# A change to a kernel

A Trainium2 kernel in raw Bass. Each change is traced through the code before it is run; then its result is given, and at the end why.

## The inputs

From the reference program:

~~~python
kernel_name = 'mk_adaln_ffn_d2_seqx_r4_a31d63'
~~~

The reference program's inputs, by name, type and shape:

~~~text
x: float32 [32, 64, 1024]
itok_B_0_15: int32 [32]
L0_cond_weights: float32 [16, 64, 64]
L0_ffn_w12: float32 [2048, 1024]
L0_ffn_b12: float32 [2048]
L0_ffn_w3: float32 [1024, 1024]
L0_ffn_b3: float32 [1024]
L1_cond_W: float32 [1024, 1024]
L1_cond_lora_A: float32 [16, 1024, 16]
L1_cond_lora_B: float32 [16, 16, 1024]
L1_ffn_W_org: float32 [1024, 1024]
L1_ffn_lora_down: float32 [8, 1024, 64]
L1_ffn_lora_up: float32 [8, 64, 1024]
L1_ffn_lora_keys: float32 [8, 128]
L1_ffn_Wq: float32 [128, 1024]
~~~

## The kernel

This version passes the check below. Parts that the changes do not touch are left out, as marked.

~~~python
from contextlib import ExitStack
import concourse.bass as bass
from concourse import mybir
from concourse.alu_op_type import AluOpType as ALU
F32 = mybir.dt.float32
F32R = mybir.dt.float32r
I32 = mybir.dt.int32
ACT = mybir.ActivationFunctionType
AX_X = mybir.AxisListType.X
P = 128
B, S, D = 32, 64, 1024
K = D // P
HALVES = 2
TOK = B * S // HALVES
TN = 512
TILES = TOK // TN
BT = TN // S
BH = TOK // S
PAIRS = BH // 2
RANK = 16
E, ER = 8, 64
KE = E * ER // P
NCOND = 16
COND = 0
UPGATE = COND + PAIRS
DOWN = UPGATE + 2 * K
LORA_A = DOWN + K
LINEAR = LORA_A + TILES
EXPERT_IN = LINEAR + K
FINAL = EXPERT_IN + KE
UNITS = FINAL + K + K // 2
USES = UNITS // 2
LOADS = USES - 1
BANK_USES = [22, 22, 21, 21, 2, 2]
FULLS = [22, 4, 21, 0, 1]
USE_UPGATE, USE_DOWN, USE_LINEAR, USE_EXPERT = 0, 8, 12, 16
USE_FINAL = [18, 18, 17, 17]
EXPERT_BANK = [0, 2, 4, 0]
EXPERT_USE = [16, 16, 1, 17]
EXPERT_FILL = [17, 17, 1, 18]
FINAL_FILL = [19, 1, 18]
KEY = 128
SCORE_SCALE = 1.0 / (S * KEY ** 0.5)
USE_XR = 0
def build(nc, x_pairs, x_t, idx, cond_w, w_upgate, b_upgate, w_down, b_down,
          w_linear, lora_a, lora_b, w_org, exp_in, exp_out, keys_t, wq_t, out_t):
    with ExitStack() as ctx:
        def sb(name, shape, dt=F32):
            return ctx.enter_context(nc.sbuf_tensor(name, shape, dt))
        def sem(name):
            return ctx.enter_context(nc.semaphore(name))
        even_hi, even_lo = sb("even_hi", [P, K, TOK], F32R), sb("even_lo", [P, K, TOK], F32R)
        odd_hi, odd_lo = sb("odd_hi", [P, K, TOK], F32R), sb("odd_lo", [P, K, TOK], F32R)
        inner = sb("inner", [P, 2, KE, TOK], F32R)
        g_hi, g_lo = inner[:, 0], inner[:, 1]
        xr = inner[:, :, 0]
        bs = inner[:, :, 1, 0:2 * TILES * P].rearrange("p h (s t m) -> p h s t m", s=2, t=TILES)
        w_hi, w_lo = sb("w_hi", [P, 2, K, P], F32R), sb("w_lo", [P, 2, K, P], F32R)
        w_raw = sb("w_raw", [P, 2, K * P])
        gathered = sb("gathered", [P, TILES, D])
        mix = sb("mix", [P, PAIRS, 2, P], F32R)
        work = sb("work", [P, 4, TN])
        idx_sb = sb("idx_sb", [1, B + BH], I32)
        b_up_sb = sb("b_up_sb", [P, 2 * K])
        b_dn_sb = sb("b_dn_sb", [P, K])
        keys_sb = sb("keys_sb", [P, E])
        mask = sb("mask", [P, BT])
        ident = sb("ident", [BH, BH])
        y_sum = sb("y_sum", [P, K, BH])
        q_sb = sb("q_sb", [P, BH])
        smax, sbias = sb("smax", [BH, 1]), sb("sbias", [BH, 1])
        ssum, sinv = sb("ssum", [BH, 1]), sb("sinv", [BH, 1])
        sexp = sb("sexp", [BH, E])
        coef_rows = sb("coef_rows", [BH, E, ER])
        coef = sb("coef", [P, KE, BH])
        banks = ctx.enter_context(nc.psum_tensor("banks", [P, 8, TN], F32))
        mixed = [banks[:, 4:8, :].rearrange("p a (c m) -> p (a c) m", m=2 * P),
                 banks[:, 0:4, :].rearrange("p a (c m) -> p (a c) m", m=2 * P)]
        h_sum = [work[:, 2 * j:2 * j + 2, :].rearrange("p a (c m) -> p (a c) m", m=P) for j in range(2)]
        router = banks[:, 7, :]
        small_loaded = sem("small_loaded")
        idx_loaded = sem("idx_loaded")
        mix_zeroed = sem("mix_zeroed")
        consts_made = sem("consts_made")
        raw_loaded = [sem(f"raw_loaded{s}") for s in range(2)]
        a_gathered = [sem(f"a_gathered{s}") for s in range(2)]
        w_hi_done = [sem(f"w_hi_done{s}") for s in range(2)]
        w_ready = [sem(f"w_ready{s}") for s in range(2)]
        unit_done = [sem(f"unit_done{s}") for s in range(2)]
        cond_gathered = sem("cond_gathered")
        cond_begun = sem("cond_begun")
        mix_hi_done = sem("mix_hi_done")
        mix_ready = sem("mix_ready")
        b_gathered = sem("b_gathered")
        b_hi_done = sem("b_hi_done")
        b_split = sem("b_split")
        wq_loaded = sem("wq_loaded")
        mixed_copied = sem("mixed_copied")
        h_hi_done = sem("h_hi_done")
        h_ready = [sem(f"h_ready{j}") for j in range(2)]
        mixed_free = [sem(f"mixed_free{j}") for j in range(2)]
        bank_full = [sem(f"bank_full{b}") for b in range(5)]
        bank_free = [sem(f"bank_free{b}") for b in range(6)]
# ... lines 104 to 125 left out
        stored = [sem(f"stored{b}") for b in range(4)]
        passed = sem("passed")
        FIRST = 1
        def start_from_one(eng, semaphores):
            for semaphore in semaphores:
                eng.sem_inc(semaphore, FIRST)
        def wait_alone(eng, semaphore, count):
            eng.wait_ge(semaphore, count)
            eng.sem_inc(passed, 1)
        def use(h, u):
            return h * USES + u
        def load_count(h, pair, gather_seen):
            return h * LOADS + pair + 1 - gather_seen
        def tok(t):
            return slice(t * TN, (t + 1) * TN)
        def wait_group(eng, h, b, s, fills, pair):
            if b % 2 == 0:
                eng.wait_ge(bank_full[b], h * FULLS[b] + fills)
            else:
                eng.wait_ge(unit_done[s], FIRST + use(h, pair) + 1)
        def in_order(unit):
            return unit.rearrange("p k m -> p (k m)")
        def as_gathered(raw):
            return raw.rearrange("p (b k r) -> p b k r", k=K, r=RANK)
        def of_gather(unit):
            return unit.rearrange("p k (b r) -> p b k r", r=RANK)
        def chunk(buf, k, t):
            return buf[:, bass.ds(k, 1), tok(t)].rearrange("p a n -> p (a n)")
        def gather_mixing(eng, half, js, semaphore):
            with eng.Fori(0, PAIRS) as pair:
                for j in js:
                    v = eng.value_load(idx_sb[0:1, bass.ds(half * BH + pair * 2 + j, 1)],
                                       min_val=0, max_val=NCOND - 1)
                    eng.dma_start(gathered[j * S:(j + 1) * S, 0, bass.ds(pair * S, S)],
                                  cond_w[v]).then_inc(semaphore, 16)
        def sync_engine(sp):
            sp.dma_start(idx_sb[:, 0:B], idx).then_inc(idx_loaded, 16)
            sp.dma_start(idx_sb[:, B:B + BH], idx[:, 0:BH]).then_inc(idx_loaded, 16)
            def load(h, pair, s, src, seen):
                sp.wait_ge(w_ready[s], FIRST + use(h, pair))
                sp.dma_start(w_raw[:, s, :], src).then_inc(raw_loaded[s], 16)
            def half(h):
                with sp.Fori(0, PAIRS // 2) as i:
                    for s in range(2):
                        load(h, COND // 2 + i, s, x_pairs[h * PAIRS + i * 2 + s], 0)
                with sp.Fori(0, K) as m:
                    for s in range(2):
                        load(h, UPGATE // 2 + m, s, w_upgate[m * 2 + s], 0)
                with sp.Fori(0, K // 2) as i:
                    for s in range(2):
                        load(h, DOWN // 2 + i, s, w_down[i * 2 + s], 0)
                sp.wait_ge(idx_loaded, 32)
                for t in range(TILES):
                    wait_alone(sp, w_ready[t], FIRST + use(h, LORA_A // 2))
                    with sp.Fori(0, BT) as b:
                        v = sp.value_load(idx_sb[0:1, bass.ds(h * BH + t * BT + b, 1)],
                                          min_val=0, max_val=NCOND - 1)
                        sp.dma_start(w_raw[:, t, bass.ds(b * P, P)], lora_a[v]).then_inc(a_gathered[t], 16)
                with sp.Fori(0, K // 2) as i:
                    for s in range(2):
                        load(h, LINEAR // 2 + i, s, w_linear[i * 2 + s], 1)
                for s in range(2):
                    load(h, EXPERT_IN // 2, s, exp_in[s], 1)
                sp.wait_ge(b_split, FIRST + (h + 1) * K)
                sp.dma_start(gathered[:, 0, :], wq_t).then_inc(wq_loaded, 16)
                for s in range(2):
                    load(h, EXPERT_IN // 2 + 1, s, exp_in[2 + s], 1)
                with sp.Fori(0, 2) as q:
                    srcs = [w_org[q * 4], w_org[q * 4 + 1], exp_out[q * 2],
                            w_org[q * 4 + 2], w_org[q * 4 + 3], exp_out[q * 2 + 1]]
                    for j, src in enumerate(srcs):
                        load(h, FINAL // 2 + q * 3 + j // 2, j % 2, src, 1)
            with sp.Fori(0, HALVES) as h:
                half(h)
            load(HALVES, 0, 0, x_pairs[0], 0)
        def pool_engine(pool):
            start_from_one(pool, stored)
            pool.wait_ge(idx_loaded, 32)
            gather_mixing(pool, 0, (1,), cond_gathered)
            for dst, src in ((b_up_sb, b_upgate), (b_dn_sb, b_down), (keys_sb, keys_t)):
                pool.dma_start(dst[:, :], src).then_inc(small_loaded, 16)
            pool.memset(mask[:, :], 1.0).then_inc(consts_made, 1)
            pool.memset(ident[:, :], 0.0).then_inc(consts_made, 1)
            pool.wait_ge(consts_made, 2)
            pool.affine_select(out=mask[:, :], in_=mask[:, :], compare_op=ALU.is_ge, fill=0.0, base=0,
                               pattern=[[-RANK, BT]], channel_multiplier=1).then_inc(consts_made, 1)
            pool.wait_ge(consts_made, 3)
            pool.affine_select(out=mask[:, :], in_=mask[:, :], compare_op=ALU.is_ge, fill=0.0, base=RANK - 1,
                               pattern=[[RANK, BT]], channel_multiplier=-1).then_inc(consts_made, 1)
            pool.affine_select(out=ident[:, :], in_=ident[:, :], compare_op=ALU.not_equal, fill=1.0, base=0,
                               pattern=[[-1, BH]], channel_multiplier=1).then_inc(consts_made, 1)
            def load_xres(h, n, t):
                pool.dma_start(work[:, t, :], x_t[n, :, bass.ds(h * TOK + t * TN, TN)]).then_inc(
                    xres_loaded[t], 16)
            def half(h):
                wait_alone(pool, mix_ready, 2 * h + 2)
                wait_alone(pool, b_split, FIRST + h * K)
                for b in range(BH):
                    v = pool.value_load(idx_sb[0:1, bass.ds(h * BH + b, 1)], min_val=0, max_val=NCOND - 1)
                    r = (b % BT) * RANK
                    pool.dma_start(gathered[r:r + RANK, b // BT, :], lora_b[v]).then_inc(b_gathered, 16)
                for t in range(TILES):
                    pool.wait_ge(bank_free[2 + t], FIRST + h * BANK_USES[2] + USE_DOWN)
                    load_xres(h, 0, t)
                with pool.Fori(0, K // 2 - 1) as i:
                    for j in range(2):
                        for t in range(TILES):
                            b = 2 * j + t
                            pool.wait_ge(bank_free[b], FIRST + h * BANK_USES[b] + USE_DOWN + i + 1)
                            load_xres(h, i * 2 + j + 1, t)
                for t in range(TILES):
                    pool.wait_ge(bank_free[t], FIRST + h * BANK_USES[t] + USE_DOWN + K // 2)
                    load_xres(h, K - 1, t)
                wait_alone(pool, q_full, FIRST + h + 1)
                gather_mixing(pool, h + 1, (0, 1), cond_gathered)
                with pool.Fori(0, K // 2) as i:
                    for b in range(4):
                        pool.wait_ge(out_ready[b], h * (K // 2) + i + 1)
                        pool.dma_start(out_t[i * 2 + b // 2, :, bass.ds(h * TOK + (b % 2) * TN, TN)],
                                       work[:, b, :]).then_inc(out_stored[b], 16)
                    for b in range(4):
                        pool.wait_ge(out_stored[b], (h * (K // 2) + i + 1) * 16)
                        pool.sem_inc(stored[b], 1)
            with pool.Fori(0, HALVES) as h:
                half(h)
        def tensor_engine(pe):
            start_from_one(pe, unit_done + [q_full])
            def product(out, stat_hi, stat_lo, mov_hi, mov_lo, start, stop):
                pe.matmul(out, stat_hi, mov_hi, start=start, stop=False)
                pe.matmul(out, stat_hi, mov_lo, start=False, stop=False)
                return pe.matmul(out, stat_lo, mov_hi, start=False, stop=stop)
            def chunks(b, s, hi, lo, t, count=K, tile0=0, start=True, stop=True, last_wait=None):
                for k in range(count):
                    if k == count - 1 and last_wait is not None:
                        last_wait()
                    last = product(banks[:, b, :], w_hi[:, s, tile0 + k, :], w_lo[:, s, tile0 + k, :],
                                   hi[:, k, tok(t)], lo[:, k, tok(t)],
                                   start and k == 0, stop and k == count - 1)
                return last
            def half(h):
                wait_alone(pe, mix_ready, 2 * h + 2)
                with pe.Fori(0, PAIRS // 2) as i:
                    for j in range(2):
                        pe.wait_ge(w_ready[j], FIRST + use(h, COND // 2 + i) + 1)
                        pe.wait_ge(mixed_free[j], FIRST + h * (PAIRS // 2) + i)
                        if j == 1:
                            pe.wait_ge(bank_free[3], FIRST + h * BANK_USES[3])
                        both = mix[:, bass.ds(i * 2 + j, 1), :, :].rearrange("p a h m -> p (a h m)")
                        for c in range(K):
                            pe.matmul(mixed[j][:, c, :], w_hi[:, j, c, :], both, start=True, stop=False)
                            last = pe.matmul(mixed[j][:, c, :], w_lo[:, j, c, :], both, start=False, stop=True)
                        last.then_inc(unit_done[j], 1)
                for j in range(2):
                    wait_alone(pe, h_ready[j], FIRST + (h + 1) * (PAIRS // 2))
                with pe.Fori(0, K) as m:
                    for s in range(2):
                        pe.wait_ge(w_ready[s], FIRST + use(h, UPGATE // 2 + m) + 1)
                        for t in range(TILES):
                            b = 2 * s + t
                            pe.wait_ge(bank_free[b], FIRST + h * BANK_USES[b] + USE_UPGATE + m)
                            chunks(b, s, even_hi, even_lo, t).then_inc(unit_done[s] if t else bank_full[b], 1)
                with pe.Fori(0, K // 2) as i:
                    for s in range(2):
                        pe.wait_ge(w_ready[s], FIRST + use(h, DOWN // 2 + i) + 1)
                        for t in range(TILES):
                            b = 2 * s + t
                            pe.wait_ge(bank_free[b], FIRST + h * BANK_USES[b] + USE_DOWN + i)
                            pe.wait_ge(gated_ready[t], h * K + K - 1)
                            chunks(b, s, odd_hi, odd_lo, t,
                                   last_wait=lambda: pe.wait_ge(gated_ready[t], h * K + K),
                                   ).then_inc(unit_done[s] if t else bank_full[b], 1)
                for t in range(TILES):
                    pe.wait_ge(w_ready[t], FIRST + use(h, LORA_A // 2) + 1)
                    pe.wait_ge(x1_ready[t], h * K + K - 1)
                    chunks(4 + t, t, even_hi, even_lo, t,
                           last_wait=lambda: pe.wait_ge(x1_ready[t], h * K + K),
                           ).then_inc(unit_done[t], 1)
                with pe.Fori(0, K // 2) as i:
                    for s in range(2):
                        pe.wait_ge(w_ready[s], FIRST + use(h, LINEAR // 2 + i) + 1)
                        for t in range(TILES):
                            b = 2 * s + t
                            pe.wait_ge(bank_free[b], FIRST + h * BANK_USES[b] + USE_LINEAR + i)
                            chunks(b, s, even_hi, even_lo, t, stop=False)
                            pe.wait_ge(xr_ready[t], h + 1)
                            product(banks[:, b, :], bs[:, 0, s, t], bs[:, 1, s, t], xr[:, 0, tok(t)],
                                    xr[:, 1, tok(t)], False, True).then_inc(unit_done[s] if t else bank_full[b], 1)
                for e in range(KE):
                    s = e % 2
                    pe.wait_ge(w_ready[s], FIRST + use(h, EXPERT_IN // 2 + e // 2) + 1)
                    for t in range(TILES):
                        b = EXPERT_BANK[e] + t
                        if e in (0, 1, 3):
                            pe.wait_ge(bank_free[b], FIRST + h * BANK_USES[b] + EXPERT_USE[e])
                        pe.wait_ge(bank_free[t], FIRST + h * BANK_USES[t] + USE_EXPERT)
                        chunks(b, s, odd_hi, odd_lo, t,
                               last_wait=lambda: pe.wait_ge(bank_free[2 + t], FIRST + h * BANK_USES[2] + USE_EXPERT),
                               ).then_inc(unit_done[s] if t else bank_full[b], 1)
                        if e == 1 and t == 0:
                            pe.wait_ge(q_copied, h + 1)
# ... lines 326 to 342 left out
                with pe.Fori(0, 2) as q:
                    for j in range(6):
                        s = j % 2
                        pe.wait_ge(w_ready[s], FIRST + use(h, FINAL // 2 + q * 3 + j // 2) + 1)
                        if j % 3 < 2:
                            for t in range(TILES):
                                b = 2 * (j % 3) + t
                                pe.wait_ge(bank_free[b], FIRST + h * BANK_USES[b] + USE_FINAL[b] + q * 2 + j // 3)
                                last = chunks(b, s, odd_hi, odd_lo, t, stop=False)
                            if t == TILES - 1:
                                last.then_inc(unit_done[s], 1)
                        else:
                            for b in range(4):
                                pe.wait_ge(g_ready[b % 2], (h + 1) * KE)
                                last = chunks(b, s, g_hi, g_lo, b % 2, count=KE, tile0=KE * (b // 2),
                                              start=False)
                                last.then_inc(unit_done[s] if b == 3 else bank_full[b], 1)
            with pe.Fori(0, HALVES) as h:
                half(h)
        def scalar_engine(act):
            def split(h, pair, s, seen=0, gather=False):
                if gather:
                    act.wait_ge(a_gathered[s], (h + 1) * BT * 16)
                else:
                    act.wait_ge(raw_loaded[s], load_count(h, pair, seen) * 16)
                act.wait_ge(unit_done[s], FIRST + use(h, pair))
                raw, hi = w_raw[:, s, :], w_hi[:, s, :, :]
                act.copy(of_gather(hi) if gather else in_order(hi), as_gathered(raw) if gather else raw
                         ).then_inc(w_hi_done[s], 1)
            def split_mixing():
                for j in range(2):
                    r = slice(j * S, (j + 1) * S)
                    act.copy(mix[r, :, 0, r], gathered[r, 0, 0:PAIRS * S].rearrange("p (a d) -> p a d", a=PAIRS)
                             ).then_inc(mix_hi_done, 1)
            def half(h):
                for b in range(4):
                    wait_alone(act, stored[b], FIRST + h * (K // 2))
                act.wait_ge(bank_free[3], FIRST + h * BANK_USES[3])
                with act.Fori(0, PAIRS // 2) as i:
                    for j in range(2):
                        split(h, COND // 2 + i + j, 1 - j)
                        act.wait_ge(unit_done[j], FIRST + use(h, COND // 2 + i) + 1)
                        act.wait_ge(h_ready[j], FIRST + h * (PAIRS // 2) + i)
                        act.copy(h_sum[j], mixed[j][:, :, 0:P]).then_inc(mixed_copied, 1)
                    for j in range(2):
                        act.wait_ge(mixed_free[j], FIRST + h * (PAIRS // 2) + i + 1)
                        act.copy(even_hi[:, :, bass.ds((i * 2 + j) * P, P)], h_sum[j]).then_inc(h_hi_done, 1)
                act.wait_ge(small_loaded, 48)
                with act.Fori(0, K) as m:
                    split(h, UPGATE // 2 + m, 1)
                    for t in range(TILES):
                        wait_group(act, h, t, 0, USE_UPGATE + m + 1, UPGATE // 2 + m)
                        act.sem_inc(passed, 1)
                        act.activation(work[:, t, :], banks[:, t, :], ACT.Silu,
                                       bias=b_up_sb[:, bass.ds(m, 1)]).then_inc(bank_free[t], 1)
                    split(h, UPGATE // 2 + m + 1, 0)
                    for t in range(TILES):
                        act.wait_ge(bank_free[2 + t], FIRST + h * BANK_USES[2] + USE_UPGATE + m + 1)
                        act.copy(chunk(odd_hi, m, t),
                                 work[:, 2 + t, :]).then_inc(gated_hi_done[t], 1)
                def down(i, last):
                    for s in range(2):
                        if s == 0:
                            split(h, DOWN // 2 + i, 1)
                        else:
                            split(h, DOWN // 2 + i + 1, 0, gather=last)
                        for t in range(TILES):
                            b = 2 * s + t
                            act.wait_ge(bank_free[b], FIRST + h * BANK_USES[b] + USE_DOWN + i + 1)
                            act.copy(chunk(even_hi, i * 2 + s, t),
                                     work[:, 2 + t, :]).then_inc(x1_hi_done[t], 1)
                with act.Fori(0, K // 2 - 1) as i:
                    down(i, False)
                down(K // 2 - 1, True)
                def split_linear(pair, s, n):
                    act.wait_ge(unit_done[s], FIRST + use(h, pair))
                    act.copy(bs[:, 0, s], gathered[:, :, bass.ds(n * P, P)]).then_inc(b_hi_done, 1)
                    split(h, pair, s, seen=1)
                act.wait_ge(b_gathered, (h + 1) * BH * 16)
                split(h, LORA_A // 2, 1, gather=True)
                for t in range(TILES):
                    if t == 1:
                        split_linear(LINEAR // 2, 0, 0)
                    act.wait_ge(bank_free[4 + t], FIRST + h * BANK_USES[4] + USE_XR + 1)
                    act.copy(xr[:, 0, tok(t)], work[:, 2 + t, :]).then_inc(xr_hi_done[t], 1)
                def linear(i, last):
                    for s in range(2):
# ... lines 430 to 435 left out
                        for t in range(TILES):
                            b = 2 * s + t
                            wait_group(act, h, b, s, USE_LINEAR + i + 1, LINEAR // 2 + i)
                            act.copy(chunk(odd_hi, i * 2 + s, t),
                                     banks[:, b, :]).then_inc(y_hi_done[t], 1)
                with act.Fori(0, K // 2 - 1) as i:
                    linear(i, False)
# ... lines 443 to 448 left out
                def expert_hi(e):
                    for t in range(TILES):
                        b = EXPERT_BANK[e] + t
                        act.wait_ge(bank_free[b], FIRST + h * BANK_USES[b] + EXPERT_USE[e] + 1)
                        act.copy(g_hi[:, e, tok(t)], work[:, 2 + t, :]).then_inc(g_hi_done[t], 1)
                expert_hi(0)
                split(h, EXPERT_IN // 2 + 1, 1, seen=1)
                expert_hi(1)
                split(h, FINAL // 2, 0, seen=1)
                expert_hi(2)
                expert_hi(3)
                act.wait_ge(cond_gathered, (PAIRS + (h + 1) * BH) * 16)
                split_mixing()
                with act.Fori(0, 2) as q:
                    for j in range(1, 7):
                        split(h, FINAL // 2 + q * 3 + j // 2, j % 2, seen=1)
            act.wait_ge(idx_loaded, 32)
            gather_mixing(act, 0, (0,), cond_begun)
            split(0, 0, 0)
            act.wait_ge(mix_zeroed, 1)
            act.wait_ge(cond_begun, PAIRS * 16)
            act.wait_ge(cond_gathered, PAIRS * 16)
            split_mixing()
            with act.Fori(0, HALVES) as h:
                half(h)
        def vector_engine(dve):
            start_from_one(dve, w_ready + [b_split] + mixed_free + h_ready + bank_free)
            def lo(out, value, hi):
                return dve.tensor_tensor(out, value, hi.bitcast(F32), ALU.subtract)
            def split(h, pair, s, gather=False):
                dve.wait_ge(w_hi_done[s], use(h, pair) + 1)
                view, raw = (of_gather, as_gathered(w_raw[:, s, :])) if gather else (in_order, w_raw[:, s, :])
                lo(view(w_lo[:, s, :, :]), raw, view(w_hi[:, s, :, :])).then_inc(w_ready[s], 1)
            dve.memset(mix[:, :, :, :].bitcast(F32), 0.0).then_inc(mix_zeroed, 1)
            dve.wait_ge(mix_zeroed, 1)
            def split_mixing(half):
                for j in range(2):
                    dve.wait_ge(mix_hi_done, 2 * half + j + 1)
                    r = slice(j * S, (j + 1) * S)
                    lo(mix[r, :, 1, r], gathered[r, 0, 0:PAIRS * S].rearrange("p (a d) -> p a d", a=PAIRS),
                       mix[r, :, 0, r]).then_inc(mix_ready, 1)
            def half(h):
                with dve.Fori(0, PAIRS // 2) as i:
                    for j in range(2):
                        split(h, COND // 2 + i + j, 1 - j)
                        dve.wait_ge(mixed_copied, h * PAIRS + i * 2 + j + 1)
                        dve.tensor_tensor(h_sum[j], h_sum[j], mixed[j][:, :, P:2 * P], ALU.add
                                          ).then_inc(mixed_free[j], 1)
                    for j in range(2):
                        dve.wait_ge(h_hi_done, h * PAIRS + i * 2 + j + 1)
                        cols = bass.ds((i * 2 + j) * P, P)
                        lo(even_lo[:, :, cols], h_sum[j], even_hi[:, :, cols]).then_inc(h_ready[j], 1)
                dve.wait_ge(small_loaded, 48)
                with dve.Fori(0, K) as m:
                    split(h, UPGATE // 2 + m, 1)
                    split(h, UPGATE // 2 + m + 1, 0)
                    for t in range(TILES):
                        dve.wait_ge(bank_free[t], FIRST + h * BANK_USES[t] + USE_UPGATE + m + 1)
                        wait_group(dve, h, 2 + t, 1, USE_UPGATE + m + 1, UPGATE // 2 + m)
                        dve.scalar_tensor_tensor(out=work[:, 2 + t, :], in0=banks[:, 2 + t, :],
                                                 scalar=b_up_sb[:, bass.ds(m + K, 1)], in1=work[:, t, :],
                                                 op0=ALU.add, op1=ALU.mult).then_inc(bank_free[2 + t], 1)
                        dve.wait_ge(gated_hi_done[t], h * K + m + 1)
                        lo(chunk(odd_lo, m, t), work[:, 2 + t, :], chunk(odd_hi, m, t)).then_inc(
                            gated_ready[t], 1)
                def down(i, last):
                    for s in range(2):
                        split(h, DOWN // 2 + i + s, 1 - s, gather=last and s == 1)
                        for t in range(TILES):
# ... lines 518 to 520 left out
                            dve.scalar_tensor_tensor(out=work[:, 2 + t, :], in0=banks[:, b, :],
                                                     scalar=b_dn_sb[:, bass.ds(n, 1)], in1=work[:, t, :],
                                                     op0=ALU.add, op1=ALU.add).then_inc(bank_free[b], 1)
                            dve.wait_ge(x1_hi_done[t], h * K + n + 1)
                            lo(chunk(even_lo, n, t), work[:, 2 + t, :], chunk(even_hi, n, t)).then_inc(
                                x1_ready[t], 1)
                with dve.Fori(0, K // 2 - 1) as i:
                    down(i, False)
                down(K // 2 - 1, True)
                def split_linear(pair, s, n):
                    dve.wait_ge(b_hi_done, h * K + n + 1)
                    lo(bs[:, 1, s], gathered[:, :, bass.ds(n * P, P)], bs[:, 0, s]).then_inc(b_split, 1)
                    split(h, pair, s)
                split(h, LORA_A // 2, 1, gather=True)
                dve.wait_ge(consts_made, 5)
                for t in range(TILES):
                    if t == 1:
                        split_linear(LINEAR // 2, 0, 0)
                    dve.wait_ge(unit_done[t], FIRST + use(h, LORA_A // 2) + 1)
                    dve.tensor_tensor(work[:, 2 + t, :].rearrange("p (b n) -> p b n", n=S),
                                      banks[:, 4 + t, :].rearrange("p (b n) -> p b n", n=S),
                                      mask[:, :].unsqueeze(2).to_broadcast([P, BT, S]),
                                      ALU.mult).then_inc(bank_free[4 + t], 1)
                    dve.wait_ge(xr_hi_done[t], h + 1)
                    lo(xr[:, 1, tok(t)], work[:, 2 + t, :], xr[:, 0, tok(t)]).then_inc(xr_ready[t], 1)
                def linear(i, last):
                    for s in range(2):
# ... lines 548 to 581 left out
                def expert(e):
                    for t in range(TILES):
                        b = EXPERT_BANK[e] + t
                        wait_group(dve, h, b, e % 2, EXPERT_FILL[e], EXPERT_IN // 2 + e // 2)
                        dve.tensor_tensor(work[:, 2 + t, :].rearrange("p (b n) -> p b n", n=S),
                                          banks[:, b, :].rearrange("p (b n) -> p b n", n=S),
                                          coef[:, e, t * BT:(t + 1) * BT].unsqueeze(2).to_broadcast([P, BT, S]),
                                          ALU.mult).then_inc(bank_free[b], 1)
                        dve.wait_ge(g_hi_done[t], h * KE + e + 1)
                        lo(g_lo[:, e, tok(t)], work[:, 2 + t, :], g_hi[:, e, tok(t)]).then_inc(g_ready[t], 1)
# ... lines 592 to 598 left out
                with dve.Fori(0, 2) as q:
                    for j in range(6):
# ... lines 601 to 603 left out
                        for b in range(4):
# ... lines 605 to 611 left out
                            dve.tensor_tensor(work[:, b, :], banks[:, b, :], chunk(even_hi, n, t).bitcast(F32),
                                              ALU.add).then_inc(bank_free[b], 1)
                            dve.wait_ge(bank_free[b], FIRST + h * BANK_USES[b] + USE_FINAL[b] + i + 1)
                            dve.tensor_tensor(work[:, b, :], work[:, b, :], chunk(even_lo, n, t).bitcast(F32),
                                              ALU.add).then_inc(out_ready[b], 1)
            split(0, 0, 0)
            split_mixing(0)
            with dve.Fori(0, HALVES) as h:
                half(h)
        with nc.Block() as block:
            @block.sync
            def _(sp):
                sync_engine(sp)
            @block.gpsimd
            def _(pool):
                pool_engine(pool)
            @block.tensor
            def _(pe):
                tensor_engine(pe)
            @block.scalar
            def _(act):
                scalar_engine(act)
            @block.vector
            def _(dve):
                vector_engine(dve)
def kernel(x, itok_B_0_15, L0_cond_weights, L0_ffn_w12, L0_ffn_b12, L0_ffn_w3, L0_ffn_b3,
# ... lines 638 to 642 left out
    def units(w):
        w = np.asarray(w)
        n = w.shape[1] // P
        return w.reshape(-1, P, n, P).transpose(2, 1, 0, 3).reshape(n, P, -1)
# ... lines 647 to 663 left out
        "lora_a": lora_a.reshape(NCOND, P, K * RANK),
        "lora_b": np.asarray(L1_cond_lora_B),
        "w_org": units(np.asarray(L1_ffn_W_org).T),
        "exp_in": units(np.asarray(L1_ffn_lora_down).transpose(1, 0, 2).reshape(D, E * ER)),
        "exp_out": up.reshape(K // 2, 2, P, KE * P).transpose(0, 2, 1, 3).reshape(K // 2, P, D),
        "keys_t": np.asarray(L1_ffn_lora_keys).T,
        "wq_t": np.asarray(L1_ffn_Wq).T.reshape(K, P, KEY).transpose(1, 0, 2).reshape(P, K * KEY),
    }
    ins = {name: np.ascontiguousarray(a) for name, a in ins.items()}
    nc = bacc.Bacc("TRN2", target_bir_lowering=False, num_devices=1, dynamic_dma_scratch_size=8192)
    args = {name: nc.dram_tensor(name + "_in", a.shape, mybir.dt.from_np(a.dtype), kind="ExternalInput").ap()
            for name, a in ins.items()}
    out_t = nc.dram_tensor("out_t", (K, P, B * S), F32, kind="ExternalOutput").ap()
    build(nc, out_t=out_t, **args)
    r = run_bass_kernel_spmd(nc, [{name + "_in": a for name, a in ins.items()}], core_ids=[0])
    got = np.asarray(r.results[0]["out_t"])
    return np.ascontiguousarray(got.transpose(2, 0, 1).reshape(B, S, D))
~~~

## The check

Each version is built for the chip and then run in the instruction-level simulator with its race detector on. The run must end, and the outputs must be finite and agree with the reference within bounds. A version can fail by a data race, a semaphore race, a deadlock, NaN or inf, wrong values, a read of memory that it has not written, or a refusal by the build. The simulator fills memory that was never written with NaN and refuses most reads of bytes that still belong to an earlier tile.

## Change 1, to the kernel above

~~~diff
--- before.py
+++ after.py
@@ -21,6 +21,7 @@
 E, ER = 8, 64
 KE = E * ER // P
 NCOND = 16
+SHARE = 6
 COND = 0
 UPGATE = COND + PAIRS
 DOWN = UPGATE + 2 * K
@@ -30,7 +31,8 @@
 FINAL = EXPERT_IN + KE
 UNITS = FINAL + K + K // 2
 USES = UNITS // 2
-LOADS = USES - 1
+X_LOADS = PAIRS // 4
+LOADS = USES - 1 - X_LOADS
 BANK_USES = [22, 22, 21, 21, 2, 2]
 FULLS = [22, 4, 21, 0, 1]
 USE_UPGATE, USE_DOWN, USE_LINEAR, USE_EXPERT = 0, 8, 12, 16
@@ -57,6 +59,7 @@
         bs = inner[:, :, 1, 0:2 * TILES * P].rearrange("p h (s t m) -> p h s t m", s=2, t=TILES)
         w_hi, w_lo = sb("w_hi", [P, 2, K, P], F32R), sb("w_lo", [P, 2, K, P], F32R)
         w_raw = sb("w_raw", [P, 2, K * P])
+        x_raw = sb("x_raw", [P, 2, K * P])
         gathered = sb("gathered", [P, TILES, D])
         mix = sb("mix", [P, PAIRS, 2, P], F32R)
         work = sb("work", [P, 4, TN])
@@ -74,8 +77,7 @@
         coef_rows = sb("coef_rows", [BH, E, ER])
         coef = sb("coef", [P, KE, BH])
         banks = ctx.enter_context(nc.psum_tensor("banks", [P, 8, TN], F32))
-        mixed = [banks[:, 4:8, :].rearrange("p a (c m) -> p (a c) m", m=2 * P),
-                 banks[:, 0:4, :].rearrange("p a (c m) -> p (a c) m", m=2 * P)]
+        mixed = [banks[:, 4 * j:4 * j + 4, :].rearrange("p a (c m) -> p (a c) m", m=2 * P) for j in range(2)]
         h_sum = [work[:, 2 * j:2 * j + 2, :].rearrange("p a (c m) -> p (a c) m", m=P) for j in range(2)]
         router = banks[:, 7, :]
         small_loaded = sem("small_loaded")
@@ -83,6 +85,7 @@
         mix_zeroed = sem("mix_zeroed")
         consts_made = sem("consts_made")
         raw_loaded = [sem(f"raw_loaded{s}") for s in range(2)]
+        x_loaded = [sem(f"x_loaded{s}") for s in range(2)]
         a_gathered = [sem(f"a_gathered{s}") for s in range(2)]
         w_hi_done = [sem(f"w_hi_done{s}") for s in range(2)]
         w_ready = [sem(f"w_ready{s}") for s in range(2)]
@@ -135,7 +138,11 @@
         def use(h, u):
             return h * USES + u
         def load_count(h, pair, gather_seen):
-            return h * LOADS + pair + 1 - gather_seen
+            return h * LOADS + pair - X_LOADS + 1 - gather_seen
+        def cond_source(h, q, j):
+            if j % 4 < 2:
+                return w_raw[:, j % 4, :], raw_loaded[j % 4], (h * LOADS + q + 1 + j // 4) * 16
+            return x_raw[:, j - 2, :], x_loaded[j - 2], (h * X_LOADS + q + 1) * 16
         def tok(t):
             return slice(t * TN, (t + 1) * TN)
         def wait_group(eng, h, b, s, fills, pair):
@@ -151,8 +158,8 @@
             return unit.rearrange("p k (b r) -> p b k r", r=RANK)
         def chunk(buf, k, t):
             return buf[:, bass.ds(k, 1), tok(t)].rearrange("p a n -> p (a n)")
-        def gather_mixing(eng, half, js, semaphore):
-            with eng.Fori(0, PAIRS) as pair:
+        def gather_mixing(eng, half, js, semaphore, pairs=(0, PAIRS)):
+            with eng.Fori(*pairs) as pair:
                 for j in js:
                     v = eng.value_load(idx_sb[0:1, bass.ds(half * BH + pair * 2 + j, 1)],
                                        min_val=0, max_val=NCOND - 1)
@@ -161,13 +168,17 @@
         def sync_engine(sp):
             sp.dma_start(idx_sb[:, 0:B], idx).then_inc(idx_loaded, 16)
             sp.dma_start(idx_sb[:, B:B + BH], idx[:, 0:BH]).then_inc(idx_loaded, 16)
+            sp.wait_ge(idx_loaded, 32)
+            gather_mixing(sp, 0, (0, 1), cond_begun, (SHARE, PAIRS))
             def load(h, pair, s, src, seen):
                 sp.wait_ge(w_ready[s], FIRST + use(h, pair))
                 sp.dma_start(w_raw[:, s, :], src).then_inc(raw_loaded[s], 16)
             def half(h):
-                with sp.Fori(0, PAIRS // 2) as i:
-                    for s in range(2):
-                        load(h, COND // 2 + i, s, x_pairs[h * PAIRS + i * 2 + s], 0)
+                with sp.Fori(0, PAIRS // 4) as q:
+                    for j in range(4):
+                        raw, loaded, _ = cond_source(h, q, j)
+                        sp.wait_ge(w_ready[j % 2], FIRST + use(h, q if j < 2 else q * 2))
+                        sp.dma_start(raw, x_pairs[h * PAIRS + q * 4 + j]).then_inc(loaded, 16)
                 with sp.Fori(0, K) as m:
                     for s in range(2):
                         load(h, UPGATE // 2 + m, s, w_upgate[m * 2 + s], 0)
@@ -201,7 +212,7 @@
         def pool_engine(pool):
             start_from_one(pool, stored)
             pool.wait_ge(idx_loaded, 32)
-            gather_mixing(pool, 0, (1,), cond_gathered)
+            gather_mixing(pool, 0, (1,), cond_gathered, (0, SHARE))
             for dst, src in ((b_up_sb, b_upgate), (b_dn_sb, b_down), (keys_sb, keys_t)):
                 pool.dma_start(dst[:, :], src).then_inc(small_loaded, 16)
             pool.memset(mask[:, :], 1.0).then_inc(consts_made, 1)
@@ -264,24 +275,24 @@
                 return last
             def half(h):
                 wait_alone(pe, mix_ready, 2 * h + 2)
+                wait_alone(pe, bank_free[3], FIRST + h * BANK_USES[3])
                 with pe.Fori(0, PAIRS // 2) as i:
                     for j in range(2):
                         pe.wait_ge(w_ready[j], FIRST + use(h, COND // 2 + i) + 1)
                         pe.wait_ge(mixed_free[j], FIRST + h * (PAIRS // 2) + i)
-                        if j == 1:
-                            pe.wait_ge(bank_free[3], FIRST + h * BANK_USES[3])
                         both = mix[:, bass.ds(i * 2 + j, 1), :, :].rearrange("p a h m -> p (a h m)")
                         for c in range(K):
                             pe.matmul(mixed[j][:, c, :], w_hi[:, j, c, :], both, start=True, stop=False)
                             last = pe.matmul(mixed[j][:, c, :], w_lo[:, j, c, :], both, start=False, stop=True)
                         last.then_inc(unit_done[j], 1)
-                for j in range(2):
-                    wait_alone(pe, h_ready[j], FIRST + (h + 1) * (PAIRS // 2))
+                wait_alone(pe, mixed_free[0], FIRST + (h + 1) * (PAIRS // 2))
                 with pe.Fori(0, K) as m:
                     for s in range(2):
                         pe.wait_ge(w_ready[s], FIRST + use(h, UPGATE // 2 + m) + 1)
                         for t in range(TILES):
                             b = 2 * s + t
+                            for j in range(2):
+                                pe.wait_ge(h_ready[j], FIRST + h * (PAIRS // 2) + (t + 1) * (PAIRS // 4))
                             pe.wait_ge(bank_free[b], FIRST + h * BANK_USES[b] + USE_UPGATE + m)
                             chunks(b, s, even_hi, even_lo, t).then_inc(unit_done[s] if t else bank_full[b], 1)
                 with pe.Fori(0, K // 2) as i:
@@ -360,13 +371,17 @@
             with pe.Fori(0, HALVES) as h:
                 half(h)
         def scalar_engine(act):
-            def split(h, pair, s, seen=0, gather=False):
+            def split(h, pair, s, seen=0, gather=False, source=None):
+                raw = w_raw[:, s, :]
                 if gather:
                     act.wait_ge(a_gathered[s], (h + 1) * BT * 16)
+                elif source:
+                    raw, loaded, count = source
+                    act.wait_ge(loaded, count)
                 else:
                     act.wait_ge(raw_loaded[s], load_count(h, pair, seen) * 16)
                 act.wait_ge(unit_done[s], FIRST + use(h, pair))
-                raw, hi = w_raw[:, s, :], w_hi[:, s, :, :]
+                hi = w_hi[:, s, :, :]
                 act.copy(of_gather(hi) if gather else in_order(hi), as_gathered(raw) if gather else raw
                          ).then_inc(w_hi_done[s], 1)
             def split_mixing():
@@ -375,18 +390,21 @@
                     act.copy(mix[r, :, 0, r], gathered[r, 0, 0:PAIRS * S].rearrange("p (a d) -> p a d", a=PAIRS)
                              ).then_inc(mix_hi_done, 1)
             def half(h):
-                for b in range(4):
-                    wait_alone(act, stored[b], FIRST + h * (K // 2))
-                act.wait_ge(bank_free[3], FIRST + h * BANK_USES[3])
-                with act.Fori(0, PAIRS // 2) as i:
-                    for j in range(2):
-                        split(h, COND // 2 + i + j, 1 - j)
-                        act.wait_ge(unit_done[j], FIRST + use(h, COND // 2 + i) + 1)
-                        act.wait_ge(h_ready[j], FIRST + h * (PAIRS // 2) + i)
-                        act.copy(h_sum[j], mixed[j][:, :, 0:P]).then_inc(mixed_copied, 1)
-                    for j in range(2):
-                        act.wait_ge(mixed_free[j], FIRST + h * (PAIRS // 2) + i + 1)
-                        act.copy(even_hi[:, :, bass.ds((i * 2 + j) * P, P)], h_sum[j]).then_inc(h_hi_done, 1)
+                with act.Fori(0, PAIRS // 4) as q:
+                    for j in range(4):
+                        split(h, COND // 2 + q * 2 + (j + 1) // 2, (j + 1) % 2, source=cond_source(h, q, j + 1))
+                        s, i = j % 2, q * 2 + j // 2
+                        for b in (2 * s, 2 * s + 1):
+                            act.wait_ge(stored[b], FIRST + h * (K // 2))
+                        act.wait_ge(h_ready[s], FIRST + h * (PAIRS // 2) + i)
+                        act.wait_ge(unit_done[s], FIRST + use(h, COND // 2 + i) + 1)
+                        act.copy(h_sum[s], mixed[s][:, :, 0:P]).then_inc(mixed_copied, 1)
+                        if s == 1:
+                            for s in range(2):
+                                act.wait_ge(mixed_free[s], FIRST + h * (PAIRS // 2) + i + 1)
+                                act.copy(even_hi[:, :, bass.ds((i * 2 + s) * P, P)], h_sum[s]).then_inc(
+                                    h_hi_done, 1)
+                act.wait_ge(h_ready[0], FIRST + (h + 1) * (PAIRS // 2))
                 act.wait_ge(small_loaded, 48)
                 with act.Fori(0, K) as m:
                     split(h, UPGATE // 2 + m, 1)
@@ -457,17 +475,17 @@
                 split(h, FINAL // 2, 0, seen=1)
                 expert_hi(2)
                 expert_hi(3)
-                act.wait_ge(cond_gathered, (PAIRS + (h + 1) * BH) * 16)
+                act.wait_ge(cond_gathered, (SHARE + (h + 1) * BH) * 16)
                 split_mixing()
                 with act.Fori(0, 2) as q:
                     for j in range(1, 7):
                         split(h, FINAL // 2 + q * 3 + j // 2, j % 2, seen=1)
             act.wait_ge(idx_loaded, 32)
-            gather_mixing(act, 0, (0,), cond_begun)
-            split(0, 0, 0)
+            gather_mixing(act, 0, (0,), cond_begun, (0, SHARE))
+            split(0, 0, 0, source=cond_source(0, 0, 0))
             act.wait_ge(mix_zeroed, 1)
-            act.wait_ge(cond_begun, PAIRS * 16)
-            act.wait_ge(cond_gathered, PAIRS * 16)
+            act.wait_ge(cond_begun, (2 * PAIRS - SHARE) * 16)
+            act.wait_ge(cond_gathered, SHARE * 16)
             split_mixing()
             with act.Fori(0, HALVES) as h:
                 half(h)
@@ -475,9 +493,10 @@
             start_from_one(dve, w_ready + [b_split] + mixed_free + h_ready + bank_free)
             def lo(out, value, hi):
                 return dve.tensor_tensor(out, value, hi.bitcast(F32), ALU.subtract)
-            def split(h, pair, s, gather=False):
+            def split(h, pair, s, gather=False, raw=None):
                 dve.wait_ge(w_hi_done[s], use(h, pair) + 1)
-                view, raw = (of_gather, as_gathered(w_raw[:, s, :])) if gather else (in_order, w_raw[:, s, :])
+                raw = w_raw[:, s, :] if raw is None else raw
+                view, raw = (of_gather, as_gathered(raw)) if gather else (in_order, raw)
                 lo(view(w_lo[:, s, :, :]), raw, view(w_hi[:, s, :, :])).then_inc(w_ready[s], 1)
             dve.memset(mix[:, :, :, :].bitcast(F32), 0.0).then_inc(mix_zeroed, 1)
             dve.wait_ge(mix_zeroed, 1)
@@ -488,16 +507,18 @@
                     lo(mix[r, :, 1, r], gathered[r, 0, 0:PAIRS * S].rearrange("p (a d) -> p a d", a=PAIRS),
                        mix[r, :, 0, r]).then_inc(mix_ready, 1)
             def half(h):
-                with dve.Fori(0, PAIRS // 2) as i:
-                    for j in range(2):
-                        split(h, COND // 2 + i + j, 1 - j)
-                        dve.wait_ge(mixed_copied, h * PAIRS + i * 2 + j + 1)
-                        dve.tensor_tensor(h_sum[j], h_sum[j], mixed[j][:, :, P:2 * P], ALU.add
-                                          ).then_inc(mixed_free[j], 1)
-                    for j in range(2):
-                        dve.wait_ge(h_hi_done, h * PAIRS + i * 2 + j + 1)
-                        cols = bass.ds((i * 2 + j) * P, P)
-                        lo(even_lo[:, :, cols], h_sum[j], even_hi[:, :, cols]).then_inc(h_ready[j], 1)
+                with dve.Fori(0, PAIRS // 4) as q:
+                    for j in range(4):
+                        split(h, COND // 2 + q * 2 + (j + 1) // 2, (j + 1) % 2, raw=cond_source(h, q, j + 1)[0])
+                        s, pair = j % 2, q * 4 + j
+                        dve.wait_ge(mixed_copied, h * PAIRS + pair + 1)
+                        dve.tensor_tensor(h_sum[s], h_sum[s], mixed[s][:, :, P:2 * P], ALU.add
+                                          ).then_inc(mixed_free[s], 1)
+                        if s == 1:
+                            for s in range(2):
+                                dve.wait_ge(h_hi_done, h * PAIRS + pair + s)
+                                cols = bass.ds((pair + s - 1) * P, P)
+                                lo(even_lo[:, :, cols], h_sum[s], even_hi[:, :, cols]).then_inc(h_ready[s], 1)
                 dve.wait_ge(small_loaded, 48)
                 with dve.Fori(0, K) as m:
                     split(h, UPGATE // 2 + m, 1)
@@ -670,7 +691,7 @@
         "wq_t": np.asarray(L1_ffn_Wq).T.reshape(K, P, KEY).transpose(1, 0, 2).reshape(P, K * KEY),
     }
     ins = {name: np.ascontiguousarray(a) for name, a in ins.items()}
-    nc = bacc.Bacc("TRN2", target_bir_lowering=False, num_devices=1, dynamic_dma_scratch_size=8192)
+    nc = bacc.Bacc("TRN2", target_bir_lowering=False, num_devices=1, dynamic_dma_scratch_size=4096)
     args = {name: nc.dram_tensor(name + "_in", a.shape, mybir.dt.from_np(a.dtype), kind="ExternalInput").ap()
             for name, a in ins.items()}
     out_t = nc.dram_tensor("out_t", (K, P, B * S), F32, kind="ExternalOutput").ap()
~~~

### Trace

1. Hunks in order.
- SHARE=6. X_LOADS = 8//4 = 2. LOADS = 29-1-2 = 26.
- `x_raw` [P,2,1024] is new. `mixed[0]` becomes banks 0-3 and `mixed[1]` banks 4-7. `x_loaded[2]` is new.
- `load_count` drops X_LOADS, and `cond_source` picks buffer, semaphore and count.
- `gather_mixing` takes a pair range. SP gathers pairs 6,7, while Pool and ACT gather 0-5.
- SP's cond loads go four per trip, into `w_raw` and `x_raw`.
- PE gets an earlier `bank_free[3]` wait, a `mixed_free[0]` wait, and per-tile `h_ready` waits in upgate.
- The ACT and DVE cond loops are unrolled by four. `stored` moves inside, and ACT's `bank_free[3]` wait goes.
- Counts of `cond_begun` and `cond_gathered` change. DMA scratch goes from 8192 to 4096.

2. Space, bytes per partition. The four even/odd buffers take 131072 and `inner` 32768, giving 163840. `w_hi` and `w_lo` bring 180224, `w_raw` 188416, `x_raw` 196608, `gathered` 204800, `mix` 212992, `work` 221184. The small ones are idx 192, biases 64+32, keys 32, mask 32, ident 64, y_sum 512, q_sb 64, four singles 16, sexp 32, coef_rows 2048 and coef 256, in all 3344. The sum is 224528. The limit is a little under 229376-4096 = 225280, so about 600 remain. Rounding the small tensors up to 32 or 64 bytes costs under 400. The Trainium skill gives 224 KiB active on trn2 less the descriptor scratch; with the scratch set to 4096, the printed tensors fit.

3. Is 4096 of scratch too little for Pool's DMAs? Pool's transfers are at most 128 rows of at most 2 KiB, or 16 rows of 4 KiB. The Trainium skill's DMA page gives about nine descriptors a side per engine for a 128-partition transfer, 16 bytes each. That is small against 4096 per ring partition. Nothing printed points to one transfer overflowing it.

4. Load counts. Each slot of `w_raw` gets per half 2 cond + 8 upgate + 4 down + 4 linear + 2 expert + 6 final = 26, which equals LOADS. Upgate m=0 gives `load_count(0,4,0)` = 4-2+1 = 3, the third load. Linear gives 17-2+1-1 = 15, after 14. The last final split, pair 23+3+3 = 29, gives h*26+27, the first load of the next half. At h=1 that is 53, supplied by `load(HALVES, 0, 0, x_pairs[0], 0)`.

5. `cond_source` by hand. q=0: j=0,1 use `w_raw` with count 16; j=2,3 use `x_raw[0]`, `x_raw[1]`, count 16; j=4 uses `w_raw[0]`, count 32. q=1: j=1 has 32, j=2,3 have 32 on `x_loaded`, and j=4 has 48, the upgate load. For h=1, `x_loaded` reaches 48 and 64. SP writes the same places in the same order.

6. Can SP overwrite a raw buffer too soon? At q=1, j<2 waits `w_ready[s]` for FIRST+1, so use 0, its previous reader, is done. j≥2 waits FIRST+2, so use 1 on `x_raw` is done. At h=1, q=0 both wait FIRST+29. DVE raises `w_ready` after its `lo`, and it waited on ACT's `w_hi_done`, so both readers are covered. Consecutive DMAs on one `x_loaded` are separated by that same chain. Upgate's first load waits FIRST+4, which the splits of uses 0-3 reach without it: no cycle.

7. ACT and DVE loops, q=0. j=0 splits unit 1 into slot 1, pair 0. j=1 splits unit 2 into slot 0, pair 1, from `x_raw[0]`. j=2 splits unit 3 into slot 1, and j=3 unit 4 into slot 0, pair 2. DVE takes `raw` from the same call. The inner `for s` changes s only after its last outer use. DVE's `h*PAIRS + pair + s` with pair=1 waits 1, then 2, on columns 0 and 128. At q=1, j=3, pair=7, it waits 7 and 8 on columns 768 and 896. ACT's i=3 writes those same columns.

8. First gathers. Pool raises `cond_gathered` 6 times and ACT waits 96. ACT raises `cond_begun` 6 times and SP 4, giving 160; the wait is (16-6)*16 = 160. Two queues share this semaphore, but only the complete total is waited for, so no partial mix satisfies it. All 16 blocks of `gathered` are written, and SP waits `idx_loaded` 32 before reading indices. Later counts are 6+16(h+1), matching Pool.

9. Do removed waits expose `work`, `even` or the banks at h=1? ACT now waits `stored` for b=0,1 before `h_sum[0]` and b=2,3 before `h_sum[1]`. `stored[3]` = 5 follows Pool's `out_stored` wait, hence DVE's last `out_ready`, hence the last reads of `even_hi`. ACT first writes `even_hi` after all four waits. DVE's `even_lo` writes follow through `h_hi_done`. The dropped `bank_free[3]` is therefore covered.

10. PSUM. PE's first cond matmul now writes banks 0-3 and needs the previous finals evacuated. `wait_alone(pe, bank_free[3], ...)` asks for 22 at h=1; DVE frees b=0..3 in order and bank 3 last. `mixed[1]` on banks 4-7 starts later than `mixed[0]` did before, behind the same `mix_ready`; the router's code is left out in part, but this order is only stricter.

11. Upgate starts earlier. It writes banks 0-3 after `mixed_free[0]` reaches FIRST+4(h+1). DVE's last add on banks 0-3 raises that, and it waited on ACT's copy through `mixed_copied`. Remaining reads are of banks 4-7, so no bank is shared. Tile 0 needs tokens 0-511, pairs 0-3, two `h_ready` increments per j; tile 1 waits for four. ACT may meanwhile write columns 768 and up: disjoint bytes.

12. Does early upgate overwrite `h_sum`? ACT's Silu writes `work[:, 0]` and `work[:, 1]`; the new wait on `h_ready[0]` puts that after DVE's last `lo` of `h_sum[0]`. DVE writes `work[:, 2]` only after `bank_full[2]`, which PE raises after tile 1's wait on both `h_ready` at full count. The gap closes there.

13. Deadlock. PE at m=0, tile 1, waits for `h_ready`, which needs ACT's and DVE's last cond trip. That trip needs slot 0's upgate load, which waits `w_ready[0]` FIRST+4, set by use 3 at q=1, j=1. At h=1, ACT's `stored` waits need only finals already issued. No engine waits on work queued behind itself.

14. No fault was found. The riskiest access is PE's upgate write to banks 0-3 during the last cond pairs, closed by `wait_alone(pe, mixed_free[0], FIRST + (h + 1) * (PAIRS // 2))`. Remaining doubt lies in the about 600 spare bytes and the semaphore shared by two queues. The forecast is a pass.

Verdict before the run: it passes the check (chance of passing: 82 in 100).

### Result

The version passed the check.

## Why change 1 passed

A near version failed with a data race:

~~~text
RaceCondition: Single-core race (core 0)
WRITE(work) without proper synchronization with prior op READ(work) which is DVE instruction #27, but this WRITE is only synchronized with DVE instructions through #26.
Prior Instruction I-3049 : DVE TensorTensor out=[dt.float32r@even_lo_set:R[DVE_tmp_3056][[8192, 128], [1024, 8], [1, 128]]] in=[dt.float32@work_set:[[2048, 128], [1, 1024]], dt.float32@even_hi_set:R[DVE_tmp_3054][[8192, 128], [1024, 8], [1, 128]]] op=AluOpType.subtract  update:S[h_ready0]++1
[cut]
~~~

From that version to this one:

~~~diff
--- before.py
+++ after.py
@@ -405,4 +405,5 @@
                                 act.copy(even_hi[:, :, bass.ds((i * 2 + s) * P, P)], h_sum[s]).then_inc(
                                     h_hi_done, 1)
+                act.wait_ge(h_ready[0], FIRST + (h + 1) * (PAIRS // 2))
                 act.wait_ge(small_loaded, 48)
                 with act.Fori(0, K) as m:
~~~

The weakest place is the hand-over of `work` from the cond loop to upgate. `h_sum[0]` is `work` slots 0 and 1, which Silu overwrites at m=0.

PE's first upgate tile asks only `h_ready` at `FIRST + h * (PAIRS // 2) + (t + 1) * (PAIRS // 4)`, two increments of four at t=0. So `bank_full[0]` can rise before DVE's last `lo` of `h_sum[0]`. `act.wait_ge(h_ready[0], FIRST + (h + 1) * (PAIRS // 2))` makes ACT wait for that `lo`.

The near version lacks exactly this line. Its message names the earlier read: a subtract over 1024 columns of `work` that updates `h_ready0`. Counting DVE's instructions from 1 (memset, one split, two mixing splits, then twelve per trip) puts #26 at the last add, whose `mixed_free[1]` ACT awaits, and #27 at the last `lo` of `h_sum[0]`, both in half 0. The write is not named; it is likely the t=0 Silu into `work[:, 0, :]`, since t=1 follows `unit_done[0]`, behind all four increments.

In the kernel before the change PE's `wait_alone(pe, h_ready[j], ...)` before upgate protected it. The deciding rule, that a write must be ordered after an earlier engine's read, comes from the message; the Trainium skill calls unsynced concurrent access a real hazard. The near version on a chip: not run.

The trace in hindsight. The forecast was right. Step 12 decided it: it asked whether early upgate overwrites `h_sum` and closed Silu's writes with the new `h_ready[0]` wait, the one line the near version lacks. Step 11 supplied the other half, tile 0 needing two increments and tile 1 four. Step 14 ranked PE's write to banks 0-3 as the riskiest access, while the near version shows a failure at the reuse of `work`.

Recounted: 224528 bytes against a little under 225280, 26 loads per slot, 160 on `cond_begun`, 22 for `bank_free[3]` at h=1.

Step 3 leans on a guess about how scratch is used, and steps 9 and 10 partly on left-out final and router lines. The pass settles the about 600 spare bytes and the shared semaphore for the build and simulator, not for the chip.

To carry over. When a consumer's start is relaxed from all of a loop's completions to part of them, list every buffer that the old full wait also protected, here `work` reused by Silu, and find the wait that now orders each reuse after its last reader.
